# A change to a kernel

A Trainium2 kernel in raw Bass. Each change is traced through the code before it is run; then its result is given, and at the end why.

## The inputs

The reference program's inputs, by name, type and shape:

~~~text
L0_attn_a_X: float32 [8, 512, 128]
L0_attn_a_w_qkv: float32 [128, 3072]
L0_attn_a_w_kvkv: float32 [128, 4096]
L0_attn_a_w_out: float32 [1024, 128]
L0_attn_a_b_out: float32 [128]
L0_attn_b_Wq: float32 [6, 128, 128]
L0_attn_b_bq: float32 [6, 128]
L0_attn_b_Wk: float32 [6, 128, 128]
L0_attn_b_bk: float32 [6, 128]
L0_attn_b_Wv: float32 [6, 128, 128]
L0_attn_b_bv: float32 [6, 128]
L0_attn_b_Wo: float32 [6, 128, 128]
L0_attn_b_bo: float32 [6, 128]
L0_attn_b_omega: float32 [6, 8, 8]
L0_attn_b_g1: float32 [6, 128]
L0_attn_b_be1: float32 [6, 128]
L0_attn_b_W1: float32 [6, 128, 512]
L0_attn_b_bf1: float32 [6, 512]
L0_attn_b_W2: float32 [6, 512, 128]
L0_attn_b_bf2: float32 [6, 128]
L0_attn_b_g2: float32 [6, 128]
L0_attn_b_be2: float32 [6, 128]
L0_ffn_gate_w: float32 [16, 128]
L0_ffn_expert_bias: float32 [16]
L0_ffn_w_gate: float32 [16, 128, 128]
L0_ffn_w_up: float32 [16, 128, 128]
L0_ffn_w_down: float32 [16, 128, 128]
L0_ffn_shared_gate_w: float32 [128, 128]
L0_ffn_shared_up_w: float32 [128, 128]
L0_ffn_shared_down_w: float32 [128, 128]
~~~

## The kernel

This version passes the check below. Parts that the changes do not touch are left out, as marked.

~~~python
from contextlib import ExitStack
import concourse.bass as bass
import concourse.mybir as mybir
import numpy as np
F32 = mybir.dt.float32
BF16 = mybir.dt.bfloat16
F32R = mybir.dt.float32r
ALU = mybir.AluOpType
ACT = mybir.ActivationFunctionType
AX = mybir.AxisListType
P = 128
TILES = 4
SEQ = TILES * P
LN_EPS = 1e-5
STAGES = ("a", "ffn", "b", "ffn")
def norm_block(nc, mem, groups, attention, tag, loads=None):
    with ExitStack() as ctx:
        def sb(name, shape, dt=F32):
            return ctx.enter_context(nc.sbuf_tensor(tag + name, shape, dt))
        def sem(name):
            return ctx.enter_context(nc.semaphore(tag + name))
# ... lines 22 to 35 left out
        with nc.Block() as block:
# ... lines 37 to 48 left out
            def _(dve):
                def statistics(g):
# ... lines 51 to 53 left out
                    at = slice(g * TILES, (g + 1) * TILES)
# ... lines 55 to 61 left out
                    nc.vector.tensor_scalar(var_eps[:, at], mean_var[:, at, 1], LN_EPS, None,
                                            ALU.add).then_inc(eps_done, 1)
# ... lines 64 to 82 left out
            def _(pool):
                if attention:
                    pool.wait_ge(consts, 1)
                for g in range(groups):
                    at = slice(g * TILES, (g + 1) * TILES)
# ... lines 88 to 90 left out
                    if attention:
# ... lines 92 to 96 left out
                        nc.gpsimd.tensor_tensor(x4, x4, mem["b_out4"][:], ALU.add).then_inc(biased, 1)
            if attention:
# ... lines 99 to 109 left out
                def _(act):
                    for g in range(groups):
                        act.wait_ge(turned, g + 1)
                        nc.scalar.copy(mem["xT"][:, g * SEQ:(g + 1) * SEQ], ps_t[g % 2][:]).then_inc(xT_done, 1)
def fills(plan, steps, bank):
    return sum(plan.FILLS[step].split().count(bank) for step in steps)
class Slot:
    def __init__(self, plan, steps, passed, slots, group, layer, parity, new_weights=False, build=None, final=False):
# ... lines 118 to 124 left out
        self.shift = 0 if steps is plan.LEAD else 1
# ... lines 126 to 129 left out
    def fill(self, bank, step):
        plan = self.plan
        n = sum(fills(plan, p, bank) for p in self.passed) + fills(plan, self.steps[:self.steps.index(step)], bank)
        return self.slots * fills(plan, plan.SLOT, bank) + n
def pipeline(e, plan, weights_in, weights_out, body, order=None):
    def run(slot, sequence):
        for step in slot.steps if order is None else [step for step in order if plan.joins(step, slot.steps)]:
            if step != "weights":
# ... lines 138 to 140 left out
    B, once = plan.B, [plan.LEAD, plan.FIRST]
    weights_in(0, None)
    run(Slot(plan, plan.LEAD, [], 0, 0, 0, 0, new_weights=True), {"in": 0, "next": 1})
    run(Slot(plan, plan.FIRST, once[:1], 0, 0, 0, 0), {"in": 1, "next": 2})
    def layer(l, final):
        g = l * B
        def slot(z, parity, **more):
            return Slot(plan, plan.SLOT, once, g + (z - 1), g + z, l, parity, **more)
        weights_out(l, slot(1, 1, final=final))
# ... lines 150 to 152 left out
        if final:
            run(Slot(plan, plan.TAIL, once, g + (B - 2), g + (B - 1), l, 1), {"out": B - 2})
            run(Slot(plan, plan.END, once + [plan.TAIL], g + (B - 2), g + B, l, 0), {"out": B - 1})
        else:
            run(slot(B - 1, 1, new_weights=True), {"in": 0, "next": 1, "out": B - 2})
            run(slot(B, 0), {"in": 1, "next": 2, "out": B - 1})
    for l in range(plan.LAYERS):
        layer(l, l == plan.LAYERS - 1)
# ... lines 161 to 171 stand in the diff
    BANKS = ["a0", "a1", "a2", "s0", "s1", "t0", "t1", "z"]
    WITH = dict(rot="Ys", scale="inc")
    END = "T3 W3 inv outs".split()
    FIRST = [step for step in SLOT if step not in ("T3", "W3", "inv", "outs")]
    TAIL = [step for step in SLOT if step[0] in "STWio" and step not in ("St", "inc")]
    def joins(self, step, steps):
        return self.WITH.get(step, step) in steps
def attention_block(nc, mem, ins, B):
    H, HD, EPS = 16, 64, 1e-8
    PAIRS = H // 2
    U = 2 * TILES
    D_MAJOR = dict(q=0, k=1, kk=2, vk=4)
# ... lines 184 to 186 left out
    with ExitStack() as ctx:
        def sb(name, shape, dt=F32):
            return ctx.enter_context(nc.sbuf_tensor("a_" + name, shape, dt))
        def sem(name):
            return ctx.enter_context(nc.semaphore("a_" + name))
        staged = sb("staged", [P, 6 * P])
        w_hi, w_lo = sb("w_hi", [P, 5 * P], F32R), sb("w_lo", [P, 5 * P], F32R)
        w_o = sb("w_o", [P, P])
        x_hi, x_lo = sb("x_hi", [P, SEQ], F32R), sb("x_lo", [P, SEQ], F32R)
        qv = sb("qv", [P, TILES, 2, P])
        kkT = sb("kkT", [P, SEQ])
        k_own, k_swap = sb("k_own", [P, SEQ]), sb("k_swap", [P, SEQ])
# ... lines 199 to 206 stand in the diff
        norm8 = sb("norm8", [P, U])
        tok = [sb(f"tok{i}", [P, TILES, 3 * P]) for i in range(2)]
        keys = [sb(f"keys{i}", [P, SEQ]) for i in range(2)]
        query = [sb(f"query{i}", [P, SEQ]) for i in range(2)]
        scale = [sb(f"scale{i}", [P, U]) for i in range(2)]
        neg_max = sb("neg_max", [P, U])
        shift = sb("shift", [P, U])
        row_sum = sb("row_sum", [P, U])
        inv_sum = sb("inv_sum", [P, U])
        prob = [[sb(f"prob{i}_{h}", [P, SEQ]) for h in range(2)] for i in range(2)]
        probT = [sb(f"probT{i}", [P, 2, SEQ]) for i in range(2)]
        inv_wide = sb("inv_wide", [P, U, HD])
        inv_rows = sb("inv_rows", [P, SEQ])
        headsT = sb("headsT", [P, SEQ])
        ps = {k: ctx.enter_context(nc.psum_tensor("a_" + k, [P, 512], F32)) for k in ("a2", "t0", "t1", "z")}
        ps_a = ctx.enter_context(nc.psum_tensor("a_a", [P, 2, 512], F32))
# ... lines 223 to 233 stand in the diff
        made_in, made_out, w_built, wrapped = sem("made_in"), sem("made_out"), sem("w_built"), sem("wrapped")
        def begin(e, names):
            for n in names.split():
                e.sem_inc(s[n], 1)
        def wait(e, name, slot, n):
            e.wait_ge(s[name], slot.of(PHASE[name]) * EVENTS[name] + (n + 1))
        def wait_filled(e, bank, slot, step):
            e.wait_ge(filled[bank], slot.fill(bank, step) + 2)
        def wait_emptied(e, bank, slot, step):
            e.wait_ge(emptied[bank], slot.fill(bank, step) + 2)
        def wait_free(e, bank, slot, step):
            e.wait_ge(emptied[bank], slot.fill(bank, step) + 1)
        def wait_staged(e, hp, slot, step=None):
            e.wait_ge(w_loaded, (hp + 1) * 16)
            if slot is not None:
                for bank in ("a0", "a1", "a2"):
                    e.wait_ge(filled[bank], slot.fill(bank, step or slot.steps[0]) + 1)
            e.nop(nofuse=True)
        def rows(h):
            return slice(h * HD, (h + 1) * HD)
        with nc.Block() as block:
            @block.sync
            def _(sp):
# ... lines 257 to 271 left out
                def body(step, slot, sequence):
                    if step == "P3":
                        wait_emptied(sp, "a0", slot, "P3")
                        swap(k_swap, k_own, s["k_swapped"])
                    elif step == "Ys":
                        wait_emptied(sp, "a0", slot, "Ys")
# ... lines 278 to 284 left out
            def _(pool):
# ... lines 286 to 293 left out
                def body(step, slot, sequence):
                    if step in ("X", "Xn"):
                        ahead = 2 * (step == "Xn")
                        if ahead:
                            wait_filled(pool, "a1", slot, "P3")
                            pool.nop(nofuse=True)
                        x_ = sequence_of(mem["xT"], sequence["in" if step == "X" else "next"])
                        nc.gpsimd.tensor_copy(x_hi[:], x_).then_inc(s["xcopy"], 1)
                        wait(pool, "xcopy", slot, ahead + 1)
                        pool.nop(nofuse=True)
                        nc.gpsimd.tensor_tensor(x_lo[:], x_, x_hi[:].bitcast(F32), ALU.subtract).then_inc(s["xcopy"], 1)
                    elif step == "W3":
                        wait(pool, "inv", slot, 1)
                        pool.nop(nofuse=True)
                        nc.gpsimd.tensor_copy(inv_wide[:], inv_sum[:].unsqueeze(2).broadcast_to([P, U, HD])
                                              ).then_inc(s["wide"], 1)
                    elif step == "P3":
                        wait(pool, "k_swapped", slot, 32)
                        pool.nop(nofuse=True)
                        nc.gpsimd.tensor_tensor(k_sin[:], k_swap[:], mem["sin_swap"][:], ALU.mult).then_inc(s["k_sind"], 1)
                        wait(pool, "k_sind", slot, 1)
                        wait(pool, "k_cosd", slot, 1)
                        pool.nop(nofuse=True)
                        nc.gpsimd.tensor_tensor(keys[slot.parity_in][:], k_cos[:], k_sin[:], ALU.add).then_inc(s["keys"], 1)
                    elif step == "inc":
                        wait_emptied(pool, "a2", slot, "inc")
                        pool.nop(nofuse=True)
                        nc.gpsimd.tensor_tensor(norm[:], norm2[:], mem["plus_half"][:, 0:U],
                                                ALU.pow).then_inc(s["pows"], 1)
                pipeline(pool, plan, weights_in, weights_out, body)
            @block.tensor
            def _(pe):
                for k in plan.BANKS:
                    pe.sem_inc(filled[k], 1)
                def weights_in(hp, slot):
                    pass
                def weights_out(hp, slot):
                    pass
                def body(step, slot, sequence):
                    def free(bank):
                        wait_free(pe, bank, slot, step)
                    def ready(bank, of):
                        wait_emptied(pe, bank, slot, of)
                    def project(bank, operands, n=512):
                        free(bank)
# ... lines 339 to 341 left out
                        t.then_inc(filled[bank], 1)
                    def project_rows(bank, name):
                        at = D_MAJOR[name] * P
                        project(bank, lambda w, x: (w[:, at:at + P], x[:]))
                    def project_tokens(bank, c):
                        project(bank, lambda w, x: (x[:, c * P:(c + 1) * P], w[:, TOKEN_MAJOR]), 3 * P)
                    tokens = tok[slot.parity_in]
                    if step == "P0":
# ... lines 350 to 352 left out
                        wait(pe, "xcopy", slot, 2)
                        free("a0")
                        free("a1")
                        project_rows("a0", "q")
                        project_rows("a1", "vk")
                    elif step == "P1":
                        project_tokens("a2", 0)
                        project_tokens("a0", 1)
                    elif step == "P2":
                        project_tokens("a1", 2)
                        project_tokens("a2", 3)
# ... lines 364 to 384 stand in the diff
                        ready("a1", "P2")
                        ready("a2", "P2")
# ... lines 387 to 413 stand in the diff
                        for c in range(TILES):
                            for r in range(4):
                                at = c * P + 32 * r
                                t = nc.tensor.matmul(ps["a2"][32 * r:32 * (r + 1), 2 * c:2 * c + 2],
                                                     zk_upto[:, at:at + 32], mem["twos_own"][:], start=True, stop=True)
                        t.then_inc(filled["a2"], 1)
                    elif step == "inv":
                        pe.wait_ge(s["wide"], slot.of("out") + 2)
                        free("t0")
# ... lines 423 to 426 left out
                        t.then_inc(filled["t0"], 1)
                    elif step == "outs":
                        pe.wait_ge(emptied["z"], slot.fill("z", "inv") + 1)
                        pe.wait_ge(made_out, slot.layer + 2)
                        free("a2")
                        for c in range(TILES):
                            t = nc.tensor.matmul(ps["a2"][:, c * P:(c + 1) * P], headsT[:, c * P:(c + 1) * P],
                                                 w_o[:], start=True, stop=True)
                        t.then_inc(filled["a2"], 1)
                    elif step[0] == "S":
                        c = int(step[1])
                        if c == 0:
                            pe.wait_ge(s["keys"], slot.of("mix") + 2)
                            pe.wait_ge(s["query"], slot.of("mix") + 2)
                        own = slice(c * P, (c + 1) * P)
                        for h in range(2):
                            free(f"s{h}")
                        for h in range(2):
                            nc.tensor.matmul(ps[f"s{h}"][:, 0:(c + 1) * P], query[slot.parity][rows(h), own],
                                             keys[slot.parity][rows(h), 0:(c + 1) * P], start=True, stop=False)
                        for half in range(2):
                            for h in range(2):
                                t = nc.tensor.matmul(ps[f"s{h}"][:, c * P + half * HD:(c + 1) * P],
                                                     mem["ident16"][rows(h), half, :],
                                                     mem["future16"][rows(h), half, half * HD:P],
                                                     start=False, stop=half == 1)
                                if half:
                                    t.then_inc(filled[f"s{h}"], 1)
                    elif step[0] == "T":
# ... lines 456 to 458 left out
                        for h in range(2):
                            bank, at = banks[h % len(banks)], (h * n if len(banks) == 1 else 0)
                            wait_emptied(pe, f"s{h}", slot, f"S{c}") if c < TILES - 1 else wait_free(pe, f"s{h}", slot, "T3")
# ... lines 462 to 466 left out
                            if len(banks) == 2 or h == 1:
                                t.then_inc(filled[bank], 1)
                    elif step[0] == "W":
# ... lines 470 to 475 left out
                        for j in range(c + 1):
                            for h in range(2):
                                t = nc.tensor.matmul(ps["z"][rows(h), c * P:(c + 1) * P],
# ... lines 479 to 481 left out
                                                     skip_group_check=True)
                        if c == TILES - 1:
                            t.then_inc(filled["z"], 1)
                pipeline(pe, plan, weights_in, weights_out, body)
            @block.scalar
            def _(act):
                for k in plan.BANKS:
                    act.sem_inc(emptied[k], 1)
# ... lines 490 to 492 left out
                def weights_out(hp, slot):
                    wait_staged(act, hp, slot)
                    nc.scalar.copy(w_o[:], staged[:, 5 * P:6 * P]).then_inc(made_out, 1)
                    act.wait_ge(made_out, hp + 2)
                    act.nop(nofuse=True)
                def body(step, slot, sequence):
                    def full(bank):
                        wait_filled(act, bank, slot, step)
                    if step == "P0":
                        for n in range(2):
                            full(f"a{n}")
                            nc.scalar.copy(qv[:, :, n, :], ps[f"a{n}"].rearrange("p (c n) -> p c n", c=TILES)
                                           ).then_inc(emptied[f"a{n}"], 1)
                    elif step in ("P1", "P2"):
                        if step == "P1":
                            act.wait_ge(filled["z"], slot.fill("z", "P2") + 1)
                            act.nop(nofuse=True)
                        for n, bank in enumerate(plan.FILLS[step].split()):
                            full(bank)
                            nc.scalar.copy(tok[slot.parity_in][:, 2 * (step == "P2") + n, :],
                                           ps[bank][:, 0:3 * P]).then_inc(emptied[bank], 1)
                    elif step == "P3":
                        for dst, bank in ((k_own, "a0"), (kkT, "a1")):
                            full(bank)
                            nc.scalar.copy(dst[:], ps[bank]).then_inc(emptied[bank], 1)
# ... lines 518 to 525 stand in the diff
                    elif step[0] == "T":
                        c = int(step[1])
                        n, banks = (c + 1) * P, plan.FILLS[step].split()
                        for i, bank in enumerate(banks):
                            hs = slice(0, 2) if len(banks) == 1 else slice(i, i + 1)
                            full(bank)
                            nc.scalar.copy(probT[c % 2][:, hs, 0:n],
                                           ps[bank][:, 0:2 * n // len(banks)].rearrange("p (h n) -> p h n", n=n)
                                           ).then_inc(emptied[bank], 1)
                    elif step[0] == "S":
                        c = int(step[1])
                        wait(act, "shifts", slot, c + 1)
                        if c == 0:
                            act.wait_ge(s["inv"], slot.of("mix") + 1)
                            act.nop(nofuse=True)
                        for h in range(2):
                            k = 2 * c + h
                            nc.scalar.activation(prob[c % 2][h][:, 0:(c + 1) * P], ps[f"s{h}"][:, 0:(c + 1) * P],
                                                 ACT.Exp, bias=shift[:, k:k + 1], scale=scale[slot.parity][:, k:k + 1],
                                                 accum_out=row_sum[:, k:k + 1]).then_inc(emptied[f"s{h}"], 1)
                pipeline(act, plan, weights_in, weights_out, body, plan.ACT)
            @block.vector
# ... lines 548 to 554 stand in the diff
                    nc.vector.tensor_copy(w_hi[:], staged[:, 0:5 * P]).then_inc(w_built, 1)
                    dve.wait_ge(w_built, hp + 1)
                    nc.vector.tensor_tensor(w_lo[:], staged[:, 0:5 * P], w_hi[:].bitcast(F32),
                                            ALU.subtract).then_inc(made_in, 1)
                def weights_out(hp, slot):
                    pass
                def body(step, slot, sequence):
                    def full(bank):
                        wait_filled(dve, bank, slot, step)
# ... lines 564 to 591 stand in the diff
                                                     ALU.add).then_inc(s["zk_sums"], 1)
                    elif step == "inc":
                        full("a2")
                        nc.vector.tensor_scalar(norm2[:], ps["a2"][:, 0:U], float(HD * HD), 0.0,
                                                ALU.add, ALU.max).then_inc(emptied["a2"], 1)
                    elif step == "rot":
                        wait_emptied(dve, "a0", slot, "Ys")
                        nc.vector.tensor_tensor(y_cos[:], y_own[:], mem["cos2"][:], ALU.mult).then_inc(s["y_parts"], 1)
                        wait(dve, "y_swapped", slot, 32)
                        nc.vector.tensor_tensor(y_sin[:], y_swap[:], mem["sin_swap"][:], ALU.mult).then_inc(s["y_parts"], 1)
                        wait(dve, "y_parts", slot, 2)
                        nc.vector.tensor_tensor(query[slot.parity_in][:], y_cos[:], y_sin[:], ALU.add).then_inc(s["query"], 1)
                    elif step == "scale":
                        wait(dve, "pows", slot, 1)
                        nc.vector.tensor_scalar(norm8[:], norm[:], EPS, float(HD) ** 0.5,
                                                ALU.add, ALU.mult).then_inc(s["n8"], 1)
                        wait(dve, "n8", slot, 1)
                        nc.vector.reciprocal(scale[slot.parity_in][:], norm8[:]).then_inc(s["scales"], 1)
                        wait(dve, "scales", slot, 1)
                        dve.nop(nofuse=True)
                    elif step[0] == "S":
# ... lines 613 to 616 left out
                        nc.vector.tensor_reduce(neg_max[:, two], ps_s[:, :, 0:(c + 1) * P], AX.X, ALU.max,
                                                negate=True).then_inc(s["negs"], 1)
                        wait(dve, "negs", slot, c + 1)
                        nc.vector.tensor_tensor(shift[:, two], neg_max[:, two], scale[slot.parity][:, two],
                                                ALU.mult).then_inc(s["shifts"], 1)
                    elif step == "W3":
                        for h in range(2):
                            wait_free(dve, f"s{h}", slot, "T3")
                        nc.vector.reciprocal(inv_sum[:], row_sum[:]).then_inc(s["inv"], 1)
                    elif step == "inv":
                        wait_emptied(dve, "t0", slot, "inv")
                        dve.wait_ge(filled["z"], slot.fill("z", "inv") + 1)
                        nc.vector.tensor_tensor(headsT[:], ps["z"][:], inv_rows[:], ALU.mult).then_inc(emptied["z"], 1)
                    elif step == "outs":
                        full("a2")
                        x4 = sequence_of(mem["x"], sequence["out"])
                        nc.vector.tensor_tensor(x4, ps["a2"][:], x4, ALU.add).then_inc(emptied["a2"], 1)
                pipeline(dve, plan, weights_in, weights_out, body, plan.DVE)
class TransformerPlan:
    SLOT = ("turn att project values Wo mapq A1 mapk h1 keys weights F1 sums S0 F2 nums A0 S1").split()
    LEAD = "turn project values mapq mapk keys sums S0 A0 S1".split()
# ... lines 638 to 640 left out
    DVE = "values Wo Wo_norm mapk keys weights F1 sums S0 F2 nums F2_norm S1".split()
    WITH = dict(Wo_norm="Wo", F2_norm="F2")
    FILLS = dict(weights="", turn="w0", project="w1 w0", values="n1", mapq="s0 s1", mapk="s2 s3", keys="w0 w1", sums="w0",
                 S0="s0 s1 s2 s3", S1="s0 s1 s2 s3", A0="n0", A1="n1",
                 nums="w0 n1", att="n0", Wo="n0", h1="n0", F1="s0 s1 s2 s3", F2="w1")
    def joins(self, step, steps):
        return self.WITH.get(step, step) in steps
    BANKS = ["w0", "w1", "s0", "s1", "s2", "s3", "n0", "n1"]
def transformer_block(nc, mem, ins, B):
    L, H, D, FEAT, FT = 6, 16, 8, 16, 4
    V = D + 1
    EPS = 1e-6 * FEAT
    PAIR = 2 * V
    SPAN, SPANS = P // 2, 2 * TILES
# ... lines 655 to 658 left out
    with ExitStack() as ctx:
        def sb(name, shape, dt=F32):
            return ctx.enter_context(nc.sbuf_tensor("t_" + name, shape, dt))
        def sem(name):
            return ctx.enter_context(nc.semaphore("t_" + name))
# ... lines 664 to 672 left out
        rows = sb("rows", [P, 6, P])
# ... lines 674 to 692 left out
        inv = sb("inv", [P, 2, TILES, 8])
# ... lines 694 to 702 left out
        ps = {k: ctx.enter_context(nc.psum_tensor("t_" + k, [P, 512], F32)) for k in plan.BANKS}
        filled = {k: sem("filled_" + k) for k in plan.BANKS}
        emptied = {k: sem("emptied_" + k) for k in plan.BANKS}
# ... lines 706 to 715 left out
        with nc.Block() as block:
            @block.sync
            def _(sp):
# ... lines 719 to 726 left out
                sp.wait_ge(w_loaded, L * 16 * LOADS)
            def begin(e, names):
                for n in names.split():
                    e.sem_inc(s[n], B + 1 if n == "o_new" else 1)
            def wait_staged(e, l, slot, step=None):
                e.wait_ge(w_loaded, (l + 1) * (16 * LOADS))
                if slot is not None:
                    for bank in ("w0", "w1", "s2", "s3"):
                        e.wait_ge(filled[bank], slot.fill(bank, step or slot.steps[0]) + 1)
                e.nop(nofuse=True)
            def wait(e, name, slot, n):
                e.wait_ge(s[name], slot.of(PHASE[name]) * EVENTS[name] + (n + 1 + (B if name == "o_new" else 0)))
            def wait_filled(e, bank, slot, step, n=0):
                e.wait_ge(filled[bank], slot.fill(bank, step) + (n + 2))
            def wait_emptied(e, bank, slot, step, n=0):
                e.wait_ge(emptied[bank], slot.fill(bank, step) + (n + 2))
            def wait_free(e, bank, slot, step, n=0):
                e.wait_ge(emptied[bank], slot.fill(bank, step) + (n + 1))
# ... lines 745 to 747 left out
            def _(pool):
# ... lines 749 to 751 left out
                def weights_out(l, slot):
# ... lines 753 to 756 left out
                    nc.gpsimd.tensor_tensor(be1_bf2[:], next_rows[:, 3 * P:4 * P], next_rows[:, 4 * P:5 * P],
                                            ALU.add).then_inc(made_out["pool"], 1)
# ... lines 759 to 762 left out
                def body(step, slot, sequence):
                    if step == "Wo":
                        tokens = sequence_of(mem["o"], sequence["out"]).rearrange("p (c d) -> p c d", c=TILES)
                        nc.gpsimd.tensor_tensor(o_bias[:], tokens, row(0), ALU.add).then_inc(s["o_bias"], 1)
                    if step in ("Wo", "F2"):
                        k = ("Wo", "F2").index(step)
                        wait(pool, "eps", slot, k + 1)
                        nc.gpsimd.tensor_tensor(m["rstd"][:], m["var_eps"][:],
                                                mem["minus_half"][:, 0:TILES], ALU.pow).then_inc(s["rstd"], 1)
                        wait(pool, "xn", slot, TILES * (k + 1))
# ... lines 773 to 778 left out
                        wait(pool, "scaled", slot, k + 1)
                        pool.nop(nofuse=True)
                        nc.gpsimd.tensor_tensor(out, scaled[:], b, ALU.add).then_inc(s[name], 1)
# ... lines 782 to 784 left out
            def _(pe):
                for k in plan.BANKS:
                    pe.sem_inc(filled[k], 1)
# ... lines 788 to 793 left out
                def scores(slot, t, parity):
# ... lines 795 to 797 left out
                    for u in range(SPANS):
                        for r in range(4):
# ... lines 800 to 802 left out
                            if u == SPANS - 1:
                                mm.then_inc(filled[f"s{r}"], 1)
                def attend(slot, t, parity):
                    bank = f"n{t}"
                    if t == 0:
                        wait(pe, "v_pad", slot, 1)
                        wait(pe, "kv", slot, 2)
# ... lines 810 to 813 left out
                    for u in range(SPANS):
                        at = slice(u * SPAN, (u + 1) * SPAN)
# ... lines 816 to 820 left out
                        for r in range(4):
                            mm = nc.tensor.matmul(ps[bank][strip(r), at],
                                                  v_pad[:, u, 4 * t + r, :, :].rearrange("p h n -> p (h n)"),
                                                  mixed[t][r][:, u, :], start=u == 0, stop=u == SPANS - 1,
                                                  skip_group_check=True)
                    mm.then_inc(filled[bank], 1)
                def body(step, slot, sequence):
                    def free(bank, n=0):
                        wait_free(pe, bank, slot, step, n)
                    def ready(bank, of, n=0):
                        wait_emptied(pe, bank, slot, of, n)
                    if step == "turn":
                        wait(pe, "o_now", slot, 1)
# ... lines 834 to 836 left out
                        t.then_inc(filled["w0"], 1)
                    elif step == "project":
# ... lines 839 to 843 left out
                        for bank, n in (("w1", 0), ("w0", 1)):
                            free(bank)
                            nc.tensor.matmul(ps[bank][:], w_in[:, n, :], oT[:], start=True,
                                             stop=True).then_inc(filled[bank], 1)
                    elif step == "values":
# ... lines 849 to 852 left out
                        t.then_inc(filled["n1"], 1)
                    elif step in ("mapq", "mapk"):
                        j = ("mapq", "mapk").index(step)
                        ready(("w1", "w0")[j], "project")
                        for t_, bank in enumerate((("s0", "s1"), ("s2", "s3"))[j]):
                            free(bank)
                            nc.tensor.matmul(ps[bank][:], omega[:, chunk(t_)], proj[j][t_][:], start=True,
                                             stop=True).then_inc(filled[bank], 1)
                    elif step == "keys":
                        for t_, bank in enumerate(("w0", "w1")):
# ... lines 863 to 867 left out
                            t.then_inc(filled[bank], 1)
                    elif step == "sums":
                        wait(pe, "v_tok", slot, 1)
# ... lines 871 to 873 left out
                        for t_ in range(2):
                            for c in range(TILES):
                                n = 2 if c < TILES - 1 else 1
                                at = (t_ * (SPANS - 1) + 2 * c) * PAIR
# ... lines 878 to 883 left out
                        t.then_inc(filled["w0"], 1)
                    elif step == "S0":
                        wait(pe, "kz", slot, 2)
# ... lines 887 to 889 left out
                    elif step == "S1":
                        wait(pe, "kz", slot, 4)
# ... lines 892 to 896 left out
                    elif step == "nums":
                        for t_ in range(2):
                            wait_free(pe, f"n{t_}", slot, "nums")
                        for t_, bank in enumerate(("w0", "n1")):
# ... lines 901 to 903 left out
                            t.then_inc(filled[bank], 1)
                    elif step == "att":
# ... lines 906 to 910 left out
                        t.then_inc(filled["n0"], 1)
                    elif step == "Wo":
# ... lines 913 to 920 left out
                        t.then_inc(filled["n0"], 1)
# ... lines 922 to 944 left out
            def _(act):
# ... lines 946 to 967 left out
                def body(step, slot, sequence):
# ... lines 969 to 977 left out
                    elif step == "project":
                        for j, bank in enumerate(("w1", "w0")):
                            full(bank)
                            for t_ in range(2):
                                half = slice(64 * t_, 64 * t_ + 64)
# ... lines 983 to 1000 left out
                    elif step == "h1":
                        full("n0")
                        nc.scalar.activation(h1T[:], ps["n0"][:], ACT.Identity, bias=cols[:, 1:2],
                                             scale=cols[:, 0:1]).then_inc(emptied["n0"], 1)
# ... lines 1005 to 1014 left out
            def _(dve):
# ... lines 1016 to 1058 left out
                def body(step, slot, sequence):
# ... lines 1060 to 1084 left out
                    elif step == "sums":
# ... lines 1086 to 1088 left out
                        for c in range(1, TILES):
                            wait(dve, "k_sums", slot, c)
                            at = slice(2 * c, min(2 * c + 2, SPANS - 1))
# ... lines 1092 to 1175 left out
def moe_block(nc, mem, groups, tag):
# ... lines 1177 to 1179 left out
    with ExitStack() as ctx:
        def sb(name, shape, dt=F32):
            return ctx.enter_context(nc.sbuf_tensor(tag + name, shape, dt))
        def bank(name):
            return ctx.enter_context(nc.psum_tensor(tag + name, [P, 512], F32))
        def sem(name):
            return ctx.enter_context(nc.semaphore(tag + name))
# ... lines 1187 to 1223 left out
        with nc.Block() as block:
# ... lines 1225 to 1282 left out
            def _(act):
                for w, (hi, lo), at in STEPS:
                    nc.scalar.copy(hi[:, at], w[:, at]).then_inc(w_hi_done, 1)
                def copy_turned(g, parity):
                    act.wait_ge(turned, g + 1)
                    nc.scalar.copy(xT[:], ps_t[:]).then_inc(xT_done, 1)
                    nc.scalar.copy(x_hi[parity][:], ps_t[:]).then_inc(x_hi_done, 1)
# ... lines 1290 to 1315 left out
            def _(dve):
# ... lines 1317 to 1324 left out
                def normalise(g, piece):
# ... lines 1326 to 1328 left out
                    elif piece == 1:
# ... lines 1330 to 1334 left out
                        nc.vector.tensor_scalar(var_eps[:], mean_var[:, :, 1], LN_EPS, None,
                                                ALU.add).then_inc(eps_done, 1)
# ... lines 1337 to 1346 left out
                def choose(g, parity, piece):
                    done = g * ROUTE + 1
                    if piece == 0:
                        dve.wait_ge(score_done, g + 1)
                        nc.vector.tensor_tensor(select[:], score[:],
                                                mem["expert_bias"][:].unsqueeze(1).broadcast_to([P, TILES, E]),
                                                ALU.add).then_inc(route_step, 1)
# ... lines 1354 to 1364 left out
                    elif piece == 3:
# ... lines 1366 to 1370 left out
                        nc.vector.reduce_sum(total[:], picked[:], AX.X).then_inc(route_step, 1)
# ... lines 1372 to 1384 left out
                def work(g, parity):
# ... lines 1386 to 1420 left out
                    nc.vector.tensor_tensor(x_tile(g, 0, TILES), x_tile(g, 0, TILES),
                                            acc[:].rearrange("p c d -> p (c d)"), ALU.add).then_inc(group_done, 1)
# ... lines 1423 to 1426 left out
        mem = {}
# ... lines 1428 to 1480 left out
def lay_out(t):
# ... lines 1482 to 1489 left out
    HHD = t[f + "w_out"].shape[0]
    HD, pairs = 64, HHD // P
# ... lines 1492 to 1498 left out
    L = t[f + "Wq"].shape[0]
    a["t_sq"] = np.concatenate([t[f + n] for n in ("Wq", "Wk", "Wv", "Wo")], axis=2)
    a["t_w1"] = t[f + "W1"]
    a["t_w2"] = t[f + "W2"].reshape(L, -1, P, P).transpose(0, 2, 1, 3).reshape(L, P, -1)
    heads, _, at = feature_places()
    omega = np.zeros((L, P // 2, 2 * P), np.float32)
    for col in range(2 * P):
        row = heads[col] % 8 * 8
        omega[:, row:row + 8, col] = t[f + "omega"][:, :, at[col]]
    a["t_omega"] = omega
    columns = [t[f + n][:, :, None] for n in ("bq", "bk", "g1", "be1")]
    a["t_cols"] = np.concatenate(columns + [t[f + "bf1"].reshape(L, -1, P).transpose(0, 2, 1)], axis=2)
    a["t_rows"] = np.concatenate([t[f + n] for n in ("bv", "bo", "g1", "be1", "bf2", "g2", "be2")], axis=1)
    return a
def feature_places():
    col = np.arange(2 * P)
    half, strip, head, sign, m = col // P, col // 32 % 4, col // 16 % 2, 1 - 2 * (col // 8 % 2), col % 8
    return 8 * half + 2 * strip + head, sign, m
def tables(HD):
    f32 = np.float32
    i, j = np.arange(P)[:, None], np.arange(P)[None, :]
    freq = (f32(1.0) / f32(10000.0) ** (np.arange(0, HD, 2, dtype=f32) / f32(HD))).astype(f32)
    angle = np.repeat(np.arange(SEQ, dtype=f32)[:, None] * freq[None, :], 2, axis=1).T
    cos, sin = np.cos(angle).astype(f32), np.sin(angle).astype(f32)
    eye = np.eye(HD, dtype=f32) * f32(HD ** 0.5)
    sin_swap = sin.copy()
    sin_swap[0::2] *= -1
    ident, future = np.eye(P, dtype=f32), np.where(j > i, f32(-1e30), f32(0.0))
    bf16 = mybir.dt.np(BF16)
    key, query = i % (P // 2), j[:, :P // 2]
    heads, _, _ = feature_places()
    root = 8 ** -0.25
    squares = (np.arange(P)[:, None] - P // 2) // 8 == heads[None, :] % 8
    return {
        "upto": (key <= query).astype(f32),
        "half_norm": (squares * f32(-0.5 * root * root)).astype(f32),
        "own_head": (heads[:P, None] == np.arange(8 * 9)[None, :] // 9).astype(f32),
# ... lines 1536 to 1542 stand in the diff
    }
def kernel(**inputs):
    import concourse.bacc as bacc
    from concourse.bass_utils import run_bass_kernel_spmd
    t = {k: np.asarray(v) for k, v in inputs.items()}
    arrays = {k: np.ascontiguousarray(v) for k, v in lay_out(t).items()}
    nc = bacc.Bacc("TRN2", target_bir_lowering=False, num_devices=1)
    ins = {k: nc.dram_tensor("in_" + k, list(v.shape), mybir.dt.from_np(v.dtype), kind="ExternalInput").ap()
# ... lines 1551 to 1555 left out
~~~

## The check

Each version is built for the chip and then run in the instruction-level simulator with its race detector on. The run must end, and the outputs must be finite and agree with the reference within bounds. A version can fail by a data race, a semaphore race, a deadlock, NaN or inf, wrong values, a read of memory that it has not written, or a refusal by the build. The simulator fills memory that was never written with NaN and refuses most reads of bytes that still belong to an earlier tile.

## Change 1, to the kernel above

~~~diff
--- before.py
+++ after.py
@@ -161,11 +161,11 @@
 def sequence_of(tokens, z):
     return tokens[:, z * SEQ:(z + 1) * SEQ] if isinstance(z, int) else tokens[:, bass.ds(z * SEQ, SEQ)]
 class AttentionPlan:
-    SLOT = ("P0 T3 S0 P1 W3 inv P2 S1 L0 outs T0 P3 weights T1 St L1 Xn S2 W0 W1 Yi Ys T2 S3 W2 inc").split()
-    LEAD = "X P0 P1 P2 L0 P3 L1 Xn St Yi Ys inc".split()
+    SLOT = ("P0 T3 S0 P1 W3 inv P2 S1 L outs T0 P3 weights T1 St Xn S2 W0 Yi W1 Ys T2 S3 W2 inc").split()
+    LEAD = "X P0 P1 P2 L P3 Xn St Yi Ys inc".split()
     ACT = "P0 T3 S0 P1 inv P2 S1 T0 P3 T1 S2 Ys T2 S3".split()
-    DVE = "W3 S0 inv S1 L0 outs P3 weights St L1 S2 Ys S3 inc rot scale".split()
-    FILLS = dict(X="", Xn="", Yi="", P0="a0 a1", P1="a2 a0", P2="a1 a2", L0="a0 a1", P3="a0 a1", St="a2", L1="a0 a1",
+    DVE = "W3 S0 inv S1 L outs P3 weights St S2 Ys S3 inc rot scale".split()
+    FILLS = dict(X="", Xn="", Yi="", P0="a0 a1", P1="a2 a0", P2="a1 a2", L="a0 a1", P3="a0 a1", St="a2",
                  Ys="a0 a1", inc="a2", inv="t0", outs="a2", T0="t0", weights="", T1="t1", T2="t0 t1", T3="t0 t1",
                  **{f"S{c}": "s0 s1" for c in range(TILES)},
                  **{f"W{c}": "z" if c == TILES - 1 else "" for c in range(TILES)})
@@ -199,8 +199,8 @@
         k_cos, k_sin = sb("k_cos", [P, SEQ]), sb("k_sin", [P, SEQ])
         y_own, y_swap = sb("y_own", [P, SEQ]), sb("y_swap", [P, SEQ])
         y_cos, y_sin = sb("y_cos", [P, SEQ]), sb("y_sin", [P, SEQ])
-        state = sb("state", [P, TILES, HD])
-        lin = [sb(f"lin{h}", [P, TILES, 2, P]) for h in range(2)]
+        state = sb("state", [P, TILES, 2, HD])
+        lin = [sb(f"lin{h}", [P, TILES, 2, HD]) for h in range(2)]
         zk, zk_upto = sb("zk", [P, SEQ]), sb("zk_upto", [P, SEQ])
         norm2 = sb("norm2", [P, U])
         norm = sb("norm", [P, U])
@@ -223,11 +223,13 @@
         ps_s = ctx.enter_context(nc.psum_tensor("a_s", [P, 2, 512], F32))
         for n in range(2):
             ps[f"a{n}"], ps[f"s{n}"] = ps_a[:, n, :], ps_s[:, n, :]
-        yz = ps_a[:].rearrange("p b (c a n) -> p (b c) a n", c=2, a=2)
+        yz = ps_a[:].rearrange("p s (c a n) -> p s c a n", c=TILES, a=2)
+        def by_half(tokens):
+            return tokens[:].rearrange("p (c s n) -> p s c n", c=TILES, s=2)
         filled = {k: sem("filled_" + k) for k in plan.BANKS}
         emptied = {k: sem("emptied_" + k) for k in plan.BANKS}
         EVENTS = dict(xcopy=2, k_swapped=32, k_cosd=1, k_sind=1, keys=1, y_swapped=32, y_parts=2, query=1, zk=1, zk_sums=1,
-                      statec=2, pows=1, n8=1, scales=1, negs=4, shifts=4, inv=1, wide=1)
+                      statec=3, pows=1, n8=1, scales=1, negs=4, shifts=4, inv=1, wide=1)
         PHASE = {n: "mix" if n in ("negs", "shifts") else "out" if n in ("inv", "wide") else "in" for n in EVENTS}
         s = {n: sem(n) for n in EVENTS}
         w_loaded, state_set = sem("w_loaded"), sem("state_set")
@@ -364,21 +366,20 @@
                     elif step == "P3":
                         project_rows("a0", "k")
                         project_rows("a1", "kk")
-                    elif step in ("L0", "L1"):
-                        half = int(step[1])
-                        if half == 0:
-                            ready("a0", "P0")
-                            ready("a1", "P0")
+                    elif step == "L":
                         for h in range(2):
-                            free(f"a{h}")
-                        for c in (2 * half, 2 * half + 1):
-                            for h in range(2):
-                                t = nc.tensor.matmul(ps[f"a{h}"][:, (c % 2) * 2 * P:(c % 2 + 1) * 2 * P],
-                                                     qv[rows(h), c, 1, :],
-                                                     qv[rows(h), c, :, :].rearrange("p a n -> p (a n)"),
-                                                     start=True, stop=True)
-                                if c % 2:
-                                    t.then_inc(filled[f"a{h}"], 1)
+                            ready(f"a{h}", "P0")
+                        for bank in ("a0", "a1"):
+                            free(bank)
+                        for c in range(TILES):
+                            for half in range(2):
+                                for h in range(2):
+                                    t = nc.tensor.matmul(ps[f"a{h}"][rows(half), c * P:(c + 1) * P]
+                                                         .rearrange("p (a n) -> p a n", a=2),
+                                                         qv[rows(h), c, 1, rows(half)], qv[rows(h), c, :, rows(half)],
+                                                         start=True, stop=True)
+                                    if c == TILES - 1 and half == 1:
+                                        t.then_inc(filled[f"a{h}"], 1)
                     elif step == "St":
                         ready("a2", "P1")
                         ready("a0", "P1")
@@ -387,27 +388,36 @@
                         free("a2")
                         for c in range(TILES - 1):
                             for h in range(2):
-                                t = nc.tensor.matmul(ps["a2"][rows(h), c * HD:(c + 1) * HD],
-                                                     tokens[:, c, 2 * P + h * HD:2 * P + (h + 1) * HD],
-                                                     tokens[:, c, h * HD:(h + 1) * HD], start=True, stop=True)
+                                nc.tensor.matmul(ps["a2"][rows(h), c * HD:(c + 1) * HD],
+                                                 tokens[:, c, 2 * P + h * HD:2 * P + (h + 1) * HD],
+                                                 tokens[:, c, h * HD:(h + 1) * HD], start=True, stop=True)
+                        for c in range(TILES):
+                            at = (TILES - 1 + c) * HD
+                            for h in range(2):
+                                t = nc.tensor.matmul(ps["a2"][rows(h), at:at + HD],
+                                                     tokens[rows(0), c, 2 * P + h * HD:2 * P + (h + 1) * HD],
+                                                     tokens[rows(0), c, h * HD:(h + 1) * HD], start=True, stop=True)
                         t.then_inc(filled["a2"], 1)
                     elif step == "Yi":
-                        for half in ("L0", "L1"):
-                            for h in range(2):
-                                ready(f"a{h}", half)
-                        for c in range(TILES):
-                            for h in range(2):
-                                nc.tensor.matmul(yz[rows(h), c, :, :], tokens[:, c, h * HD:(h + 1) * HD],
-                                                 lin[h][:, c, :, :], start=c % 2 == 0, stop=False, skip_group_check=True)
+                        for half in range(2):
+                            ready(f"a{half}", "P3")
+                        for c in range(TILES):
+                            for half in range(2):
+                                for h in range(2):
+                                    nc.tensor.matmul(yz[rows(h), half, c, :, :],
+                                                     tokens[rows(half), c, h * HD:(h + 1) * HD],
+                                                     lin[h][rows(half), c, :, :], start=c == 0, stop=False,
+                                                     skip_group_check=True)
                     elif step == "Ys":
                         ready("a2", "St")
                         pe.nop(nofuse=True)
-                        for c in range(TILES):
-                            for h in range(2):
-                                t = nc.tensor.matmul(yz[rows(h), c, :, :], state[rows(h), c, :], qv[rows(h), c, :, :],
-                                                     start=False, stop=c % 2 == 1, skip_group_check=True)
-                            if c % 2:
-                                t.then_inc(filled[f"a{c // 2}"], 1)
+                        for half in range(2):
+                            for c in range(TILES):
+                                for h in range(2):
+                                    t = nc.tensor.matmul(yz[rows(h), half, c, :, :], state[rows(h), c, half, :],
+                                                         qv[rows(h), c, :, rows(half)], start=False, stop=c == TILES - 1,
+                                                         skip_group_check=True)
+                            t.then_inc(filled[f"a{half}"], 1)
                     elif step == "inc":
                         wait(pe, "zk_sums", slot, 1)
                         free("a2")
@@ -518,8 +528,7 @@
                     elif step == "Ys":
                         full("a0")
                         full("a1")
-                        nc.scalar.copy(y_own[:].rearrange("p (c n) -> p c n", c=TILES), yz[:, :, 0, :]
-                                       ).then_inc(emptied["a0"], 1)
+                        nc.scalar.copy(by_half(y_own), yz[:, :, :, 0, :]).then_inc(emptied["a0"], 1)
                     elif step == "inv":
                         full("t0")
                         nc.scalar.copy(inv_rows[:], ps["t0"][:]).then_inc(emptied["t0"], 1)
@@ -548,7 +557,7 @@
             def _(dve):
                 dve.sem_inc(made_in, 1)
                 begin(dve, "k_cosd y_parts query zk zk_sums statec n8 scales negs shifts inv")
-                nc.vector.tensor_copy(state[:, 0, :], mem["state0"][:]).then_inc(state_set, 1)
+                nc.vector.tensor_copy(state[:, 0, 0, :], mem["state0"][:]).then_inc(state_set, 1)
                 dve.wait_ge(state_set, 1)
                 def weights_in(hp, slot):
                     wait_staged(dve, hp, slot, "weights")
@@ -564,28 +573,31 @@
                     if step == "P3":
                         wait_emptied(dve, "a0", slot, "P3")
                         nc.vector.tensor_tensor(k_cos[:], k_own[:], mem["cos2"][:], ALU.mult).then_inc(s["k_cosd"], 1)
-                    elif step in ("L0", "L1"):
-                        half = int(step[1])
+                    elif step == "L":
                         for h in range(2):
                             full(f"a{h}")
                             nc.vector.tensor_tensor(
-                                lin[h][:, 2 * half:2 * half + 2, :, :].rearrange("p c a n -> p c (a n)"),
-                                ps[f"a{h}"].rearrange("p (c n) -> p c n", c=2),
-                                mem["lin_mask"][:].unsqueeze(1).broadcast_to([P, 2, 2 * P]),
+                                lin[h][:].rearrange("p c a n -> p c (a n)"),
+                                ps[f"a{h}"].rearrange("p (c n) -> p c n", c=TILES),
+                                mem["lin_mask"][:].unsqueeze(1).broadcast_to([P, TILES, P]),
                                 ALU.mult).then_inc(emptied[f"a{h}"], 1)
                     elif step == "St":
                         full("a2")
                         for c in range(TILES - 1):
                             if c:
                                 wait(dve, "statec", slot, c)
-                            t = nc.vector.tensor_tensor(state[:, c + 1, :], ps["a2"][:, c * HD:(c + 1) * HD],
-                                                        mem["state0"][:] if c == 0 else state[:, c, :], ALU.add)
-                            t.then_inc(s["statec"] if c < TILES - 2 else emptied["a2"], 1)
+                            nc.vector.tensor_tensor(state[:, c + 1, 0, :], ps["a2"][:, c * HD:(c + 1) * HD],
+                                                    mem["state0"][:] if c == 0 else state[:, c, 0, :],
+                                                    ALU.add).then_inc(s["statec"], 1)
+                        wait(dve, "statec", slot, TILES - 1)
+                        nc.vector.tensor_tensor(state[:, :, 1, :],
+                                                ps["a2"][:, (TILES - 1) * HD:(2 * TILES - 1) * HD]
+                                                .rearrange("p (c n) -> p c n", c=TILES),
+                                                state[:, :, 0, :], ALU.add).then_inc(emptied["a2"], 1)
                     elif step == "Ys":
                         wait_emptied(dve, "a1", slot, "P3")
                         wait_emptied(dve, "a0", slot, "Ys")
-                        nc.vector.tensor_tensor(zk[:].rearrange("p (c n) -> p c n", c=TILES), yz[:, :, 1, :],
-                                                kkT[:].rearrange("p (c n) -> p c n", c=TILES),
+                        nc.vector.tensor_tensor(by_half(zk), yz[:, :, :, 1, :], by_half(kkT),
                                                 ALU.mult).then_inc(emptied["a1"], 1)
                         wait_emptied(dve, "a1", slot, "Ys")
                         nc.vector.tensor_tensor_scan(zk_upto[:], mem["ones"][:], zk[:], 0.0, ALU.mult,
@@ -1536,7 +1548,7 @@
         "strip_head": np.stack([(np.arange(P) // 16 % 2 == p) for p in range(2)], axis=1).astype(f32),
         "twos_own": 2.0 * (i // HD == np.arange(2)[None, :]).astype(f32), "ones": np.ones((P, SEQ), f32),
         "state0": np.concatenate([eye, eye], axis=0),
-        "lin_mask": np.concatenate([(i <= j), (i < j) + 0.5 * (i == j)], axis=1).astype(f32),
+        "lin_mask": np.concatenate([(key <= query), (key < query) + 0.5 * (key == query)], axis=1).astype(f32),
         "cos2": np.concatenate([cos, cos]), "sin_swap": np.concatenate([sin_swap, sin_swap]),
         "ident16": np.tile(ident.reshape(2, HD, P).transpose(1, 0, 2), (2, 1, 1)).astype(bf16),
         "future16": np.tile(future.reshape(2, HD, P).transpose(1, 0, 2), (2, 1, 1)).astype(bf16),
~~~

### Trace

1. The diff in order.
   - Plan: `L0`/`L1` become one `L` that fills a0 and a1. `W1` moves between `Yi` and `Ys`.
   - `state` becomes [P,4,2,64] and `lin[h]` becomes [P,4,2,64].
   - `yz` becomes (bank s, chunk c, a, n), and `by_half` is new. `statec` goes from 2 to 3 events.
   - PE: `L`, `St` (cols 192:448 of a2 are new), `Yi` and `Ys` are rewritten.
   - ACT: the `Ys` copy. DVE: the state init, `L`, `St`, `Ys`.
   - Table: `lin_mask` becomes [P,128].

2. Fill counts. Per slot, a0 is filled by P0, P1, L, P3, Ys, and a1 by P0, P2, L, P3, Ys. Call the fills before the slot F.
   - PE `L`: `ready("a0","P0")` needs emptied ≥ F+2, and `free("a0")` needs ≥ F+3, which is the initial 1 plus P0 and P1. ACT supplies both. For a1 the two are P0 and P2, also from ACT.
   - The L increments sit under `c == TILES - 1 and half == 1`, once for h=0 and once for h=1. That is one increment per bank, matching `L="a0 a1"`.
   - DVE `L` gives one `emptied` per bank. `P3` then frees on F+4, and `Ys` is read on filled ≥ F+6 (fill F+4, plus 2).
   - Counts agree for both banks.

3. Does `Yi` overwrite P3's data? `Yi` waits `ready(f"a{half}", "P3")`, emptied ≥ F+5, which ACT's copies into `k_own` and `kkT` raise. It starts with half 0 and 1 both waited for. The removed waits on L0/L1 also covered `lin`. The DVE op that writes `lin[h]` increments `emptied[a{h}]` for L, and PE passed `free` for P3 on both banks before reaching `Yi`. Both halves of the old wait are replaced.

4. Are the tokens ready? `Yi` reads all four chunks of `tokens`. `St` stands before it in SLOT and in LEAD, with `ready` for a2/P1, a0/P1, a1/P2 and a2/P2. The new half-chunk reads in `St` follow the same waits.

5. L shapes and meaning. For c=0, half=1, h=0: lhsT is `qv[0:64,0,1,64:128]`, K=64, M=64. rhs is [64,2,64], and output is a0 partitions 64:128, cols 0:128, seen as [64,2,64]. The last is c=3, cols 384:512. Partition is the key within its half, column is (a, query). Each matmul is start and stop, so clearing bank bits loses no data. Row tile h writes only bank a{h}, so no bank receives two row tiles here.

6. Mask. `key` is [128,1] holding i%64, and `query` is [1,64]. Each term is [128,64], joined to [128,128]. DVE broadcasts it to [P,4,128], while the output and a PSUM view with c=4 are also [P,4,128]. The allocation of `mem["lin_mask"]` is in omitted lines.

7. State. For slot k `statec` starts at 3k+1.
   - c=0 writes state[1,0], giving 3k+2. c=1 waits for 3k+2, c=2 waits for 3k+3, and the end is 3k+4.
   - `wait(dve, "statec", slot, TILES - 1)` is 3k+4, met by the third increment.
   - The last op then adds a2 cols 192:448 as [P,4,64] to `state[:, :, 0, :]`. Only it increments `emptied["a2"]`, so all chain writes have completed before PE passes `ready("a2","St")`.
   - `state[:,0,0]` comes from `state0` under `state_set`, before any use.

   On PE, St writes cols 0:192 and then (3+c)*64, ending at 448, inside one bank. The increment is on the very last matmul.

8. Do state writes race with the previous slot's `Ys` reads? DVE passes `full("a2")` for St(k), raised by PE matmuls later than Ys(k-1). The Trainium skill's TensorE page says matmuls complete in program order. The same argument covers `lin` against Yi(k-1), through `filled[a{h}]` of L(k).

9. The algebra. Query half 0 of chunk c needs state_c plus keys of half 0, and half 1 needs state_c plus the half-0 sum plus keys of half 1. `tokens[rows(0)]` gives exactly that sum. `Yi` pairs `tokens[rows(half)]` with `lin[h][rows(half)]`, and `Ys` pairs `state[rows(h),c,half]` with `qv[...,rows(half)]`. The a=1 part, with its 0.5 diagonal, splits the same way.

10. Accumulation bits. In `Yi` each bank/half and rows(h) gets start only at c=0. That clears the bank in two quadrants; c=1..3 then find clear bits and overwrite. `Ys` adds onto set bits. For h=1 the start touches partitions 64:128 only, leaving h=0 alone. The PSUM page's first_mm rule is satisfied for all 4 groups.

11. Row tiles sharing a bank. In `Yi` row tile = half = bank, so none is mixed. In `Ys` bank a0 takes row tile 0 on partitions 0:64 and row tile 1 on 64:128, which are different quadrants. Could Yi and Ys meet? a0 partitions 64:128 are last written by Yi(c=3, half 0, h 1) from row tile 0, then by Ys(c=0, half 0, h 1) from row tile 1. Between them stands Yi(3, half 1, h 1), which occupies the very 64×64 tile (row 1, column 1) that this Ys needs, so Ys starts after that stream has passed. For a1 there are eight Ys matmuls of half 0 between. PE order and in-order completion keep the sum right, yet no semaphore separates the row tiles, so some risk remains.

12. Readers. `yz` puts token c*128+half*64+n at bank half, col c*128+a*64+n, and `by_half` gives (s,c,n) from (c s n), both [P,2,4,64]. That is three free dimensions, within the 3-D patterns the DVE page names for tensor_tensor. ACT waits for both banks, and DVE waits for `emptied` a0 of Ys before reading either, so the two engines never meet in a bank. The tensor_tensor has one PSUM input only.

13. Reuse and order. `kkT` is rewritten in P3(k+1) after a1 was emptied by DVE's Ys(k). `qv` is rewritten after ACT's `full` on both banks of Ys. Following the orders: PE P3 needs DVE L, which precedes `outs`; PE St needs DVE `outs` before it; DVE St precedes S2, and ACT reaches Ys after S2. W1 needs T1's copy, which ACT makes before S2. No cycle shows. `weights` counts four fills on a0 in both PE and DVE terms.

14. Off-diagonal tiles such as rows 64 with output 0 start at multiples of 64, as the TensorE page permits. The K=64 tiles in St start on partition 0 like the K=128 ones, so all of St is on row tile 0.

15. Weighing: every count, shape and formula closes. The riskiest new access is Yi followed by Ys into one bank from another row tile, closed by the intervening matmul on the same tile. A pass is expected.

Verdict before the run: it passes the check (chance of passing: 82 in 100).

### Result

The version failed with a data race.

~~~text
PsumBankConflict: PSUM bank conflict (core 0): PE WRITE(a_a) and the earlier PE WRITE(a_a) both use PSUM bank 4, partitions 64-95, and nothing orders them: the earlier instruction is PE instruction #100 and engine PE is only synchronized with PE instructions through #86. PSUM collision: two Tensor Engine matmuls from different row tiles (stationary operands at SBUF partitions 0 and 64, tiling mode 64x64) write the same PSUM bank quadrant (partitions 64-127 and 64-127) without ordering. The PE array runs different row tiles of one tiling mode concurrently; on trn2 this is NRT error 1004 (PSUM_COLLISION) at 4 or more fp32 columns per matmul and silently wrong sums at 1-2 columns.
Prior Instruction I-2128 :  PE Matmult out=[dt.float32@a_a_set+65920:[[1024, 64], [1, 128]]] in=[dt.float32@a_lin1_set+384:[[512, 64], [1, 128]], dt.float32@a_tok0_set+1216:[[1536, 64], [1, 64]]] start_tensor_calc=False stop_tensor_calc=False tile_size=(64, 64) tile_position=(0, 64) 
Current Instruction I-2134 :  PE Matmult out=[dt.float32@a_a_set+65536:[[1024, 64], [1, 128]]] in=[dt.float32@a_qv_set+65536:[[1024, 64], [128, 2], [1, 64]], dt.float32@a_state_set+32768:[[512, 64], [1, 64]]] start_tensor_calc=False stop_tensor_calc=False tile_size=(64, 64) tile_position=(64, 64) 
~~~

## Trying a fix

Step 11 named this pair. I-2128 is `Yi` c=3, half 0, h=1 at position (0,64). I-2134 is `Ys` c=0, half 0, h=1 at (64,64). PE is synchronised only through #86, before #100. PE must wait for `Yi`'s completion; this also covers a1, partitions 0-63.

~~~diff
--- before.py
+++ after.py
@@ -230,5 +230,5 @@
         emptied = {k: sem("emptied_" + k) for k in plan.BANKS}
         EVENTS = dict(xcopy=2, k_swapped=32, k_cosd=1, k_sind=1, keys=1, y_swapped=32, y_parts=2, query=1, zk=1, zk_sums=1,
-                      statec=3, pows=1, n8=1, scales=1, negs=4, shifts=4, inv=1, wide=1)
+                      statec=3, pows=1, n8=1, scales=1, negs=4, shifts=4, inv=1, wide=1, y_in=1)
         PHASE = {n: "mix" if n in ("negs", "shifts") else "out" if n in ("inv", "wide") else "in" for n in EVENTS}
         s = {n: sem(n) for n in EVENTS}
@@ -328,4 +328,5 @@
                 for k in plan.BANKS:
                     pe.sem_inc(filled[k], 1)
+                begin(pe, "y_in")
                 def weights_in(hp, slot):
                     pass
@@ -405,10 +406,12 @@
                             for half in range(2):
                                 for h in range(2):
-                                    nc.tensor.matmul(yz[rows(h), half, c, :, :],
-                                                     tokens[rows(half), c, h * HD:(h + 1) * HD],
-                                                     lin[h][rows(half), c, :, :], start=c == 0, stop=False,
-                                                     skip_group_check=True)
+                                    t = nc.tensor.matmul(yz[rows(h), half, c, :, :],
+                                                         tokens[rows(half), c, h * HD:(h + 1) * HD],
+                                                         lin[h][rows(half), c, :, :], start=c == 0, stop=False,
+                                                         skip_group_check=True)
+                        t.then_inc(s["y_in"], 1)
                     elif step == "Ys":
                         ready("a2", "St")
+                        wait(pe, "y_in", slot, 1)
                         pe.nop(nofuse=True)
                         for half in range(2):
~~~

The last `Yi` matmul raises `y_in`, and `Ys` waits for it, so both banks are ordered across row tiles. `Yi` and `Ys` stand together in `LEAD`, `FIRST` and `SLOT` and in neither `TAIL` nor `END`; one event per "in" slot plus the initial 1 matches the wait. The increment precedes the wait on PE, so no cycle arises. One more semaphore and a later fault hidden so far are the remaining risks. Chance of passing: 87 in 100.

The patched version passed the check.

The run reported no race and no deadlock; the patched version was not run on a chip. The patch cures the fault: the wait on `y_in` covers a0 and a1. In `LEAD`, where `Ys` follows `Yi` directly, it gives up the overlap of the end of `Yi` with the first `Ys` matmuls, some of which share a row tile with the `Yi` writes they follow. The count rests on the left-out body of `slot.of`. Each split step is kept.

## Why change 1 failed

The rule is the Trainium skill's PSUM page's: different row tiles may not write one bank quadrant at the same time, and software must order them.

Before the change, the old `Yi` contracted all 128 partitions (`tokens[:, c, ...]`), so it used no 64-row tile, and `Ys` gave each quadrant one row tile only.

A chip is exposed too: the page measured error 1004 for such writes at four or more columns, and these have 128. Whether this exact spacing collides was not run.

The trace in hindsight. Step 11 went wrong. It found the exact pair, then dismissed it because an intervening matmul on the same tile made `Ys` start later.

That is a timing inference, not an order between row tiles. The PSUM page leaves the synchronization to software, and in-order completion helps only when something waits on the completion. The step even noted "no semaphore separates the row tiles", which was the finding.

The printed `Ys` shows it: the only wait is `ready("a2", "St")`, and `St` precedes `Yi`. For a1, the eight `Ys` matmuls between are likewise no ordering; the patched version covers that bank as well. Step 15 repeated the false closure. The counts in steps 2 and 7 hold.

To carry over. When matmuls of different row tiles write one PSUM bank, as after splitting a contraction over 128 partitions into 64-row tiles, list the row tile and output quadrant of each writer. Where two row tiles of one tiling mode meet in a quadrant, look for a wait that covers the earlier matmul's completion, which may be a wait on a later matmul, since matmuls complete in program order, or for an explicit drain between them; issue order or a matmul in between does not count.
